# A change to a kernel

A Trainium2 kernel in raw Bass. Each change is traced through the code before it is run; then its result is given, and at the end why.

## The inputs

From the reference program:

~~~python
kernel_name = 'mk_metaformer_d1_conv_nchw256_r4_eb007f'
~~~

The reference program's inputs, by name, type and shape:

~~~text
x: float32 [2, 64, 16, 16]
L0_conv_w_qk: float32 [128, 64]
L0_conv_g_qk: float32 [128]
L0_conv_b_qk: float32 [128]
L0_conv_m_qk: float32 [128]
L0_conv_v_qk: float32 [128]
L0_conv_w_v: float32 [64, 64]
L0_conv_g_v: float32 [64]
L0_conv_b_v: float32 [64]
L0_conv_m_v: float32 [64]
L0_conv_v_v: float32 [64]
L0_conv_w_p: float32 [64, 64]
L0_conv_g_p: float32 [64]
L0_conv_b_p: float32 [64]
L0_conv_m_p: float32 [64]
L0_conv_v_p: float32 [64]
L0_ffn_Wr: float32 [64, 8]
L0_ffn_br: float32 [8]
L0_ffn_ln_g: float32 [8, 64]
L0_ffn_ln_b: float32 [8, 64]
L0_ffn_W1: float32 [8, 64, 256]
L0_ffn_b1: float32 [8, 256]
L0_ffn_W2: float32 [8, 256, 64]
L0_ffn_b2: float32 [8, 64]
~~~

## The kernel

This version passes the check below. Parts that the changes do not touch are left out, as marked.

~~~python
from contextlib import ExitStack
import numpy as np
import concourse.bass as bass
from concourse import mybir
F32 = mybir.dt.float32
F32R = mybir.dt.float32r
U32 = mybir.dt.uint32
ALU = mybir.AluOpType
ACT = mybir.ActivationFunctionType
AX = mybir.AxisListType
P = 128
B, C, N = 2, 64, 256
HEADS, HD = 8, 8
AREAS = 4
T = N // AREAS
HALVES = 2
NH = N // HALVES
AH = AREAS // HALVES
HP = HEADS // 2
E, HID = 8, 256
CH = E * HID // P
CE = HID // P
EP = E // 2
EPS_BN, EPS_C, EPS_T = 1e-5, 1e-6, 1e-5
CENTER = 0
IDENT = CENTER + P
MEAN_B = IDENT + P
MEAN_D = MEAN_B + 2
HMASK = MEAN_D + 1
IOTA = HMASK + HEADS
NEGHALF = IOTA + E
QSCALE = NEGHALF + 4
FOLD = QSCALE + 8
NCONST = FOLD + C
GAMMA, BETA, MEAN, VAR = 0, 4, 8, 12
LNG = 16
LNB = LNG + E
B2 = LNB + E
B1 = B2 + EP
BR = B1 + CH
WR = BR + E
NPAR = WR + E
H_RING, G_RING = 3, 6
LAG = 2
WARM = 12
def metaformer(nc, x_split, x_double, consts, params, wqkv, wproj, w1, w2, out):
    ctx = ExitStack()
    with ctx:
        def sb(name, shape, dt=F32):
            return ctx.enter_context(nc.sbuf_tensor(name, shape, dt))
        def sem(name):
            return ctx.enter_context(nc.semaphore(name))
        xs = sb("xs", [P, N])
        xd = sb("xd", [P, B, N])
        cst = sb("cst", [P, NCONST])
        par = sb("par", [P, NPAR])
        wq = sb("wq", [P, 3, P])
        wp = sb("wp", [P, B, P])
        w1s = sb("w1s", [P, E * HID])
        w2s = sb("w2s", [P, CH, C])
        warm = sb("warm", [P, 512])
        xc = sb("xc", [P, N])
        sq = sb("sq", [P, N])
        vare = sb("vare", [P, HALVES, B])
        rstd = sb("rstd", [P, HALVES, B])
        rstdw = sb("rstdw", [P, HALVES, B, C])
        xn = sb("xn", [P, N])
# ... lines 68 to 70 left out
        vblk = sb("vblk", [P, AREAS * HP, 32])
# ... lines 72 to 75 left out
        bnst = sb("bnst", [P, 8])
        ptot = sb("ptot", [P, 1])
        xt = sb("xt", [P, B, N])
        negmax = sb("rowmax", [P, 2, HEADS])
        sdif = sb("sdif", [P, 2, HEADS, T])
        prob = sb("prob", [P, 2, HEADS * T])
        rsum = sb("rsum", [P, AREAS, HEADS])
        rz = sb("rz", [P, AREAS, HEADS])
        rzw = sb("rzw", [P, 2, HEADS, P // HEADS])
        probT = sb("probT", [P, 2, HP, P])
        rzs = sb("rzs", [P, HALVES, AH * P])
        on = sb("on", [P, HALVES, AH, B, T])
# ... lines 88 to 92 left out
        rstdw2 = sb("rstdw2", [P, HALVES, B, P])
# ... lines 94 to 104 left out
        gateT = sb("gateT", [P, HALVES, EP, B * NH])
        w1hi = sb("w1hi", [P, E * HID], F32R)
        w1lo = sb("w1lo", [P, E * HID], F32R)
        w1g = sb("w1g", [P, 2, HID])
        cb = sb("cb", [P, CH])
        hg = sb("hg", [P, G_RING, B * NH])
        yg = sb("yg", [P, 2, B * NH])
        acc = sb("acc", [P, HALVES, B * NH])
        res = sb("res", [C, HALVES, B, NH])
        tiny = sb("tiny", [P, 1])
        bank = [ctx.enter_context(nc.psum_tensor(f"bank{i}", [P, 512], F32)) for i in range(8)]
        XC = [bank[7], bank[6]]
        VARB = [bank[5], bank[4]]
        RB = [bank[3], bank[2]]
        QP = [bank[0], bank[4]]
        KP = [bank[1], bank[5]]
        VP = [bank[7], bank[6]]
        S = [bank[0], bank[1]]
        PT = [bank[2], bank[3]]
        OT = [bank[4], bank[5]]
        RZ = bank[6]
        MISC = bank[7]
        ROUT = [bank[4], bank[5]]
        GATE = [bank[4], bank[5]]
        H = [bank[0], bank[1], bank[2]]
        Y = [bank[3], bank[6]]
        FIN = [bank[4], bank[5]]
        ident = cst[:, IDENT:IDENT + P]
        (l_xs, l_cst, l_par, l_wq, l_wp, l_xd, l_w1a, l_w1b, l_w2) = (
            sem("l_" + n) for n in ("xs", "cst", "par", "wq", "wp", "xd", "w1a", "w1b", "w2"))
# ... lines 135 to 139 left out
        (a_sq, a_q, a_v, a_p, a_pt, a_rzs, a_sq2, a_th, a_g) = (sem("a_" + n) for n in (
            "sq", "q", "v", "prob", "probT", "rzs", "sq2", "tanh", "gelu"))
        (v_xc, v_vare, v_xn, v_bn, v_kaff, v_kmask, v_ptot, v_xt, v_max, v_sub, v_sum, v_rz, v_on,
         v_x1, v_xc2, v_var2, v_xn2, v_hi, v_lo, v_lg, v_top, v_g12, v_eq, v_gate, v_gateT, v_w1lo,
         v_cb, v_yg, v_acc, v_res, v_rstdw, v_rzw, v_rstdw2) = (sem("v_" + n) for n in (
            "xc", "vare", "xn", "bn", "kaff", "kmask", "ptot", "xt", "max", "sub", "sum", "rz",
            "on", "x1", "xc2", "var2", "xn2", "hi", "lo", "lg", "top", "g12", "eq", "gate",
            "gateT", "w1lo", "cb", "yg", "acc", "res", "rstdw", "rzw", "rstdw2"))
        (g_warm, g_zero, g_rstd, g_bnr, g_kmask, g_w1hi, g_w1g, g_w1lo, g_rstd2) = (
            sem("g_" + n) for n in (
                "warm", "zero", "rstd", "bnr", "kmask", "w1hi", "w1g", "w1lo", "rstd2"))
        K_DVE = 2
        LO_POOL = 4
        block = ctx.enter_context(nc.Block())
        @block.sync
        def _(sp):
            sp.dma_start(xs[:, :], x_split).then_inc(l_xs, 16)
            sp.dma_start(par[:, :], params).then_inc(l_par, 16)
            sp.dma_start(w1s[0:C, :], w1).then_inc(l_w1a, 16)
            sp.dma_start(w1s[C:P, :], w1).then_inc(l_w1b, 16)
            for f in range(HALVES):
                sp.wait_ge(v_res, f + 1)
                sp.dma_start(out[f], res[:, f]).then_inc(stored, 16)
            sp.wait_ge(stored, 16 * HALVES)
        @block.gpsimd
        def _(pool):
# ... lines 166 to 183 left out
            def w1_g(e):
                if e >= 2:
                    pool.wait_ge(g_w1lo, e - 1)
                cols = slice(e * HID, (e + 1) * HID)
                pool.tensor_scalar(w1g[:, e % 2], w1s[:, cols], par[:, LNG + e:LNG + e + 1], 1.0,
                                   ALU.mult, ALU.mult).then_inc(g_w1g, 1)
            def w1_lo(e):
                cols = slice(e * HID, (e + 1) * HID)
                pool.wait_ge(g_w1g, e + 1)
                pool.wait_ge(g_w1hi, e + 1)
                pool.tensor_tensor(w1lo[:, cols], w1g[:, e % 2], w1hi[:, cols].bitcast(F32),
                                   ALU.subtract).then_inc(g_w1lo, 1)
            def norm2(f):
                for i in range(2):
                    pool.wait_ge(v_var2, 2 * f + i + 1)
                    pool.tensor_tensor(rstd2[:, f, i], var2[:, f, i],
                                       cst[:, NEGHALF:NEGHALF + B], ALU.pow).then_inc(g_rstd2, 1)
            for a in range(K_DVE, AREAS):
                pool.wait_ge(v_kaff, a // AH + 1)
                pool.tensor_tensor(
                    kmask[:, a], kaff[:, None, a * T:(a + 1) * T].broadcast_to((P, HEADS, T)),
                    cst[:, HMASK:HMASK + HEADS, None].broadcast_to((P, HEADS, T)), ALU.mult)\
                    .then_inc(g_kmask, 1)
            for e in range(E):
                w1_hi(e)
            w1_g(0)
            for e in range(LO_POOL):
                if e + 1 < LO_POOL:
                    w1_g(e + 1)
                w1_lo(e)
            norm2(0)
            norm2(1)
        @block.scalar
        def _(act):
            act.dma_start(cst[:, :], consts).then_inc(l_cst, 16)
            act.dma_start(wq[:, :, :], wqkv).then_inc(l_wq, 16)
            act.dma_start(wp[:, :, :], wproj).then_inc(l_wp, 16)
            act.dma_start(xd[:, :, :], x_double).then_inc(l_xd, 16)
            act.dma_start(w2s[:, :, :], w2).then_inc(l_w2, 16)
            act.wait_ge(g_warm, 1)
            act.activation(tiny[:, :], warm[:, 0:1], ACT.Exp)
            act.wait_ge(p_xc, 1)
            act.activation(sq[:, 0:NH], XC[0][:, 0:NH], ACT.Square).then_inc(a_sq, 1)
            act.wait_ge(v_xc, 1)
            act.activation(sq[:, NH:N], XC[1][:, 0:NH], ACT.Square).then_inc(a_sq, 1)
            act.wait_ge(v_bn, 5)
            act.wait_ge(g_zero, 2)
            for f in range(HALVES):
# ... lines 232 to 236 left out
                                   ACT.Identity, bias=bnst[rows, 4:5], scale=bnst[rows, 0:1])\
                        .then_inc(a_q, 1)
                act.wait_ge(p_v, f + 1)
                for h in range(2):
                    rows, cols = slice(h * T, (h + 1) * T), slice(16 * h, 16 * h + 16)
                    act.activation(vblk[rows, AH * HP * f:AH * HP * (f + 1), cols],
                                   VP[f][rows, 0:AH * P].rearrange("p (a c) -> p a c", c=32)[:, :, cols],
                                   ACT.Copy).then_inc(a_v, 1)
            def exp(a):
                act.wait_ge(v_sub, a + 1)
                if a >= 2:
                    act.wait_ge(p_t, a - 1)
                    act.wait_ge(v_sum, a - 1)
                act.activation(prob[:, a % 2, :], sdif[:, a % 2].rearrange("p h j -> p (h j)"),
                               ACT.Exp).then_inc(a_p, 1)
            def turned(a):
                act.wait_ge(p_t, a + 1)
                if a >= 2:
                    act.wait_ge(p_o, a - 1)
                act.activation(probT[:, a % 2].rearrange("p h i -> p (h i)"), PT[a % 2][:, :],
                               ACT.Copy).then_inc(a_pt, 1)
            def inverse_sums(f):
                act.wait_ge(p_rz, AH * (f + 1))
                act.activation(rzs[:, f, :], RZ[:, f * AH * P:(f + 1) * AH * P], ACT.Copy,
                               scale=bnst[:, 2:3]).then_inc(a_rzs, 1)
            def squares2(f):
                act.wait_ge(p_xc2, f + 1)
                act.activation(sq2[:, f].rearrange("p b n -> p (b n)"), MISC[:, 0:B * NH],
                               ACT.Square).then_inc(a_sq2, 1)
            def tanh(f):
                act.wait_ge(v_top, 5 * f + 5)
                act.activation(th[:, f, :], dif[:, f, :], ACT.Tanh, scale=0.5).then_inc(a_th, 1)
            def gelu(f, c):
# ... lines 270 to 275 left out
                act.activation(hg[:, n % G_RING, :], H[n % H_RING][:, 0:B * NH], ACT.Gelu,
                               bias=cb[:, c:c + 1]).then_inc(a_g, 1)
            exp(0)
            turned(0)
            exp(1)
            turned(1)
            exp(2)
            inverse_sums(0)
            turned(2)
            exp(3)
            squares2(0)
            turned(3)
            inverse_sums(1)
            act.activation(tiny[:, :], warm[:, 0:1], ACT.Gelu)
            for f in range(HALVES):
                for c in range(CH):
                    if f == 0 and c == 3:
                        squares2(1)
                    if c == 1 and f == 0:
                        tanh(0)
                    if c == 9 and f == 0:
                        tanh(1)
                    gelu(f, c)
        @block.vector
        def _(dve):
            dve.wait_ge(l_par, 16)
            dve.tensor_scalar(bnv[:, :], par[:, VAR:VAR + 4], EPS_BN, None, ALU.add).then_inc(v_bn, 1)
            dve.wait_ge(p_xc, 2)
            dve.tensor_copy(xc[:, NH:N], XC[1][:, 0:NH]).then_inc(v_xc, 1)
# ... lines 305 to 332 left out
            def k_affine(f):
                dve.wait_ge(p_k, f + 1)
                dve.tensor_scalar(kaff[:, f * NH:(f + 1) * NH], KP[f][:, 0:NH], bnst[:, 1:2],
                                  bnst[:, 5:6], ALU.mult, ALU.add).then_inc(v_kaff, 1)
            def k_masked(a):
                dve.wait_ge(v_kaff, a // AH + 1)
                dve.tensor_tensor(
                    kmask[:, a], kaff[:, None, a * T:(a + 1) * T].broadcast_to((P, HEADS, T)),
                    cst[:, HMASK:HMASK + HEADS, None].broadcast_to((P, HEADS, T)), ALU.mult)\
                    .then_inc(v_kmask, 1)
            def score_max(a):
                dve.wait_ge(p_s, a + 1)
                dve.tensor_reduce(negmax[:, a % 2, :], S[a % 2][:, :].rearrange("p (h j) -> p h j", h=HEADS),
                                  AX.X, ALU.max).then_inc(v_max, 1)
            def score_sub(a):
                dve.wait_ge(v_max, a + 1)
                if a >= 2:
                    dve.wait_ge(a_p, a - 1)
                dve.tensor_tensor(sdif[:, a % 2], S[a % 2][:, :].rearrange("p (h j) -> p h j", h=HEADS),
                                  negmax[:, a % 2, :, None].broadcast_to((P, HEADS, T)),
                                  ALU.subtract).then_inc(v_sub, 1)
            def prob_sum(a):
                dve.wait_ge(a_p, a + 1)
                dve.tensor_reduce(rsum[:, a, :], prob[:, a % 2, :].rearrange("p (h j) -> p h j", h=HEADS),
                                  AX.X, ALU.add).then_inc(v_sum, 1)
            def prob_inverse(a):
                dve.wait_ge(v_sum, a + 1)
                dve.reciprocal(rz[:, a, :], rsum[:, a, :]).then_inc(v_rz, 1)
                dve.wait_ge(v_rz, a + 1)
                if a >= 2:
                    dve.wait_ge(p_rz, a - 1)
                dve.tensor_copy(rzw[:, a % 2], rz[:, a, :, None].broadcast_to((P, HEADS, P // HEADS)))\
                    .then_inc(v_rzw, 1)
            def normalise(f):
                dve.wait_ge(p_o, AH * (f + 1))
                dve.wait_ge(a_rzs, f + 1)
                dve.tensor_tensor(on[:, f].rearrange("p a b i -> p (a b i)"), OT[f][:, 0:AH * P],
                                  rzs[:, f, :], ALU.mult).then_inc(v_on, 1)
            def residual(f):
                dve.wait_ge(p_proj, f + 1)
                dve.wait_ge(v_xt, 1)
                dve.scalar_tensor_tensor(out=x1[:, f], in0=MISC[:, 0:B * NH].rearrange("p (b n) -> p b n", b=B),
                                         scalar=bnst[:, 3:4], in1=xt[:, :, f * NH:(f + 1) * NH],
                                         op0=ALU.mult, op1=ALU.add).then_inc(v_x1, 1)
            def centred2(f):
                dve.wait_ge(a_sq2, f + 1)
                dve.tensor_copy(xc2[:, f].rearrange("p b n -> p (b n)"), MISC[:, 0:B * NH])\
                    .then_inc(v_xc2, 1)
            def variance2(f):
                dve.wait_ge(p_var2, f + 1)
                dve.tensor_scalar(var2[:, f, 0, :], ROUT[f][:, 0:B], 1.0 + EPS_T, EPS_T * EPS_T,
                                  ALU.mult, ALU.add).then_inc(v_var2, 1)
                dve.tensor_scalar(var2[:, f, 1, :], ROUT[f][:, 0:B], EPS_T, None, ALU.add)\
                    .then_inc(v_var2, 1)
            def spread2(f):
                dve.wait_ge(g_rstd2, 2 * f + 1)
                dve.tensor_copy(rstdw2[:, f], rstd2[:, f, 0, :, None].broadcast_to((P, B, P)))\
                    .then_inc(v_rstdw2, 1)
            def normed2(f):
                dve.wait_ge(p_rb2, f + 1)
                dve.wait_ge(v_xc2, f + 1)
                dve.tensor_tensor(xn2[:, f, :], xc2[:, f].rearrange("p b n -> p (b n)"),
                                  MISC[:, 0:B * NH], ALU.mult).then_inc(v_xn2, 1)
                dve.wait_ge(v_xn2, f + 1)
                dve.tensor_copy(xr[:, f, :], xn2[:, f, :]).then_inc(v_hi, 1)
                dve.wait_ge(v_hi, f + 1)
                dve.tensor_tensor(xr[C:P, f, :], xn2[C:P, f, :], xr[C:P, f, :].bitcast(F32),
                                  ALU.subtract).then_inc(v_lo, 1)
# ... lines 401 to 422 left out
            def gates(f):
# ... lines 424 to 437 left out
                dve.tensor_tensor(gate[:, :, :, :], eq[:, f, 0, :, :, None].broadcast_to((P, B, E, C)),
                                  eq[:, f, 1, :, :, None].broadcast_to((P, B, E, C)), ALU.add)\
                    .then_inc(v_gate, 1)
            def gates_turned(f, i):
                dve.wait_ge(p_gate, 2 * f + i + 1)
                dve.tensor_copy(gateT[:, f, 2 * i:2 * i + 2, :].rearrange("p e n -> p (e n)"),
                                GATE[f][:, :]).then_inc(v_gateT, 1)
            def w1_lo(e):
                cols = slice(e * HID, (e + 1) * HID)
                dve.wait_ge(g_w1hi, e + 1)
                dve.scalar_tensor_tensor(out=w1lo[:, cols], in0=w1s[:, cols],
                                         scalar=par[:, LNG + e:LNG + e + 1],
                                         in1=w1hi[:, cols].bitcast(F32), op0=ALU.mult,
                                         op1=ALU.subtract).then_inc(v_w1lo, 1)
            def mix(f, p):
                n = f * EP + p
                dve.wait_ge(p_y, f * CH + 2 * CE * (p + 1))
                dve.wait_ge(v_gateT, 2 * f + p // 2 + 1)
                dst = acc[:, f, :] if p == 0 else yg[:, p % 2, :]
                dve.scalar_tensor_tensor(out=dst, in0=Y[n % 2][:, 0:B * NH], scalar=par[:, B2 + p:B2 + p + 1],
                                         in1=gateT[:, f, p, :], op0=ALU.add, op1=ALU.mult)\
                    .then_inc(v_yg, 1)
                dve.wait_ge(v_yg, n + 1)
                if p > 0:
                    if p > 1:
                        dve.wait_ge(v_acc, f * (EP - 1) + p - 1)
                    dve.tensor_tensor(acc[:, f, :], acc[:, f, :], yg[:, p % 2, :], ALU.add)\
                        .then_inc(v_acc, 1)
# ... lines 466 to 469 left out
            k_affine(0)
            k_masked(0)
            k_affine(1)
            score_max(0)
            score_sub(0)
            k_masked(1)
            dve.wait_ge(p_pt, 1)
            dve.tensor_scalar(ptot[:, :], MISC[:, 384:385], bnst[:, 3:4], bnst[:, 7:8], ALU.mult, ALU.add)\
                .then_inc(v_ptot, 1)
            score_max(1)
            score_sub(1)
            prob_sum(0)
            prob_inverse(0)
            dve.wait_ge(l_xd, 16)
            dve.wait_ge(v_ptot, 1)
            dve.tensor_scalar(xt[:, :, :].rearrange("p b n -> p (b n)"), xd[:, :, :].rearrange("p b n -> p (b n)"),
                              ptot[:, 0:1], None, ALU.add).then_inc(v_xt, 1)
            score_max(2)
            score_sub(2)
            prob_sum(1)
            prob_inverse(1)
            dve.wait_ge(p_cb, 1)
            dve.tensor_tensor(cb[:, :], MISC[:, 400:400 + CH], par[:, B1:B1 + CH], ALU.add)\
                .then_inc(v_cb, 1)
            normalise(0)
            score_max(3)
            score_sub(3)
            residual(0)
            prob_sum(2)
            prob_inverse(2)
            variance2(0)
            centred2(0)
            prob_sum(3)
            prob_inverse(3)
            spread2(0)
            normed2(0)
            for e in range(LO_POOL, E):
                w1_lo(e)
            router(0)
            normalise(1)
            gates(0)
            residual(1)
            variance2(1)
            centred2(1)
            gates_turned(0, 0)
            gates_turned(0, 1)
            spread2(1)
            normed2(1)
            mix(0, 0)
            router(1)
            mix(0, 1)
            gates(1)
            mix(0, 2)
            gates_turned(1, 0)
            gates_turned(1, 1)
            mix(0, 3)
            result(0)
            for p in range(EP):
                mix(1, p)
            result(1)
        @block.tensor
        def _(pe):
            pe.wait_ge(g_warm, 1)
            for _ in range(WARM):
                pe.matmul(bank[0][:, :], warm[:, 0:P], warm[:, :], start=True, stop=True)
            pe.wait_ge(l_xs, 16)
            pe.wait_ge(l_cst, 16)
            for f in range(HALVES):
                pe.matmul(XC[f][:, 0:NH], cst[:, CENTER:CENTER + P], xs[:, f * NH:(f + 1) * NH],
                          start=True, stop=True).then_inc(p_xc, 1)
            for f in range(HALVES):
                pe.wait_ge(a_sq, f + 1)
                pe.matmul(VARB[f][:, 0:B], sq[:, f * NH:(f + 1) * NH], cst[:, MEAN_B:MEAN_B + B],
                          start=True, stop=True).then_inc(p_var, 1)
            for f in range(HALVES):
                pe.wait_ge(v_rstdw, f + 1)
                pe.transpose(RB[f][:, 0:NH], rstdw[:, f].rearrange("p b c -> p (b c)"), ident)\
                    .then_inc(p_rb, 1)
            pe.wait_ge(l_wq, 16)
            for f in range(HALVES):
                pe.wait_ge(v_xn, f + 1)
                x_f = xn[:, f * NH:(f + 1) * NH]
                if f == 1:
                    pe.wait_ge(v_vare, 2)
                pe.matmul(KP[f][:, 0:NH], wq[:, 1, :], x_f, start=True, stop=True).then_inc(p_k, 1)
                pe.matmul(QP[f][:, 0:NH], wq[:, 0, :], x_f, start=True, stop=True).then_inc(p_q, 1)
                if f == 0:
                    pe.wait_ge(v_xc, 2)
                    pe.wait_ge(a_sq, 2)
                for i in range(AH):
                    tok = xn[:, (AH * f + i) * T:(AH * f + i + 1) * T]
                    for h in range(2):
                        mm = pe.matmul(VP[f][h * T:(h + 1) * T, i * P:(i + 1) * P], tok, wq[:, 2, :],
                                       start=True, stop=True)
                mm.then_inc(p_v, 1)
            def scores(a):
                if a < 2:
                    pe.wait_ge(a_q, 2 * B if a == 1 and AH == 1 else B)
                    pe.wait_ge(v_kaff, 1)
                if a >= 2:
                    pe.wait_ge(a_q, 2 * B)
                    pe.wait_ge(v_sub, a - 1)
                if a < K_DVE:
                    pe.wait_ge(v_kmask, a + 1)
                else:
                    pe.wait_ge(g_kmask, a - K_DVE + 1)
                pe.matmul(S[a % 2][:, :], qblk[:, a].rearrange("p b i -> p (b i)"),
                          kmask[:, a].rearrange("p h j -> p (h j)"), start=True, stop=True)\
                    .then_inc(p_s, 1)
            def turn(a):
                pe.wait_ge(a_p, a + 1)
                if a < 2:
                    pe.wait_ge(v_xn, 2)
                else:
                    pe.wait_ge(a_pt, a - 1)
                for h in range(HP):
                    mm = pe.transpose(PT[a % 2][:, h * P:(h + 1) * P], prob[:, a % 2, h * P:(h + 1) * P], ident)
                mm.then_inc(p_t, 1)
            def attend(a):
                f, i = a // AH, a % AH
                pe.wait_ge(a_pt, a + 1)
                pe.wait_ge(a_v, 2 * (f + 1))
                if a == 0:
                    pe.wait_ge(a_q, 2 * B)
                    pe.wait_ge(v_kaff, 2)
                for h in range(HP):
                    mm = pe.matmul(OT[f][32 * h:32 * h + 32, i * P:(i + 1) * P], vblk[:, a * HP + h, :],
                                   probT[:, a % 2, h, :], start=True, stop=True)
                mm.then_inc(p_o, 1)
            def inverse_rows(a):
                f = a // AH
                pe.wait_ge(v_rzw, a + 1)
                if a == 0:
                    pe.wait_ge(a_v, 2 * HALVES)
                if a == AH:
                    pe.wait_ge(a_rzs, 1)
                pe.transpose(RZ[:, a * P:(a + 1) * P], rzw[:, a % 2].rearrange("p h r -> p (h r)"), ident).then_inc(p_rz, 1)
            def shift_of_v():
                pe.wait_ge(l_wp, 16)
                pe.wait_ge(v_bn, 5)
                pe.wait_ge(a_v, 2)
                pe.matmul(MISC[:, 384:385], wp[:, 0, :], bnst[:, 6:7], start=True, stop=True)\
                    .then_inc(p_pt, 1)
            def expert_bias(c0, c1):
                if c0 == 0:
                    pe.wait_ge(l_w1a, 16)
                    pe.wait_ge(l_w1b, 16)
                    pe.wait_ge(v_ptot, 1)
                for c in range(c0, c1):
                    e = c // CE
                    mm = pe.matmul(MISC[:, 400 + c:401 + c], w1s[:, c * P:(c + 1) * P],
                                   par[:, LNB + e:LNB + e + 1], start=True, stop=True)
                if c1 == CH:
                    mm.then_inc(p_cb, 1)
            def project(f):
                pe.wait_ge(v_on, f + 1)
                if f == 0:
                    pe.wait_ge(v_cb, 1)
                else:
                    pe.wait_ge(v_xn2, 1)
                for b in range(B):
                    mm = pe.matmul(MISC[:, b * NH:(b + 1) * NH], wp[:, b, :], on[:, f, :, b, :],
                                   start=True, stop=True)
                mm.then_inc(p_proj, 1)
            def centre2(f):
                pe.wait_ge(v_x1, f + 1)
                pe.matmul(MISC[:, 0:B * NH], cst[:, CENTER:CENTER + P],
                          x1[:, f].rearrange("p b n -> p (b n)"), start=True, stop=True).then_inc(p_xc2, 1)
            def var2_rows(f):
                pe.wait_ge(a_sq2, f + 1)
                for b in range(B):
                    mm = pe.matmul(ROUT[f][:, b:b + 1], sq2[:, f, b, :], cst[:, MEAN_D:MEAN_D + 1],
                                   start=True, stop=True)
                mm.then_inc(p_var2, 1)
            def spread2(f):
                pe.wait_ge(v_rstdw2, f + 1)
                pe.wait_ge(v_xc2, f + 1)
                for b in range(B):
                    mm = pe.transpose(MISC[:, b * NH:(b + 1) * NH], rstdw2[:, f, b, :], ident)
                mm.then_inc(p_rb2, 1)
            def logits(f):
                pe.wait_ge(v_xc2, f + 1)
                pe.wait_ge(v_var2, 2 * f + 2)
                for b in range(B):
                    mm = pe.matmul(ROUT[f][:, 64 + b * E:64 + (b + 1) * E], xc2[:, f, b, :],
                                   par[:, WR:WR + E], start=True, stop=True)
                mm.then_inc(p_lg, 1)
            def gate_rows(f, i):
                if i == 0:
                    pe.wait_ge(v_gate, f + 1)
                else:
                    pe.wait_ge(v_gateT, 2 * f + 1)
                for p in range(2 * i, 2 * i + 2):
                    for b in range(B):
                        mm = pe.transpose(GATE[f][:, ((p % 2) * B + b) * NH:((p % 2) * B + b + 1) * NH],
                                          gate[:, b, 2 * p:2 * p + 2, :].rearrange("p e c -> p (e c)"), ident)
                mm.then_inc(p_gate, 1)
            def hidden(f, c):
                n = f * CH + c
                e = c // CE
                if f == 0 and c % CE == 0:
                    pe.wait_ge(g_w1hi, e + 1)
                    if e < LO_POOL:
                        pe.wait_ge(g_w1lo, e + 1)
                    else:
                        pe.wait_ge(v_w1lo, e - LO_POOL + 1)
                if c == 0:
                    pe.wait_ge(v_lo, f + 1)
                if n >= H_RING:
                    pe.wait_ge(a_g, n - H_RING + 1)
# ... lines 680 to 697 left out
            def sum_rows(f):
                pe.wait_ge(v_acc, (EP - 1) * (f + 1))
                pe.wait_ge(v_gateT, 2 * f + 2)
                pe.matmul(FIN[f][0:C, 0:B * NH], cst[:, FOLD:FOLD + C], acc[:, f, :], start=True, stop=True)\
                    .then_inc(p_fin, 1)
            scores(0)
            scores(1)
            shift_of_v()
            turn(0)
            expert_bias(0, 4)
            scores(2)
            attend(0)
            inverse_rows(0)
            expert_bias(4, 10)
            turn(1)
            expert_bias(10, CH)
            scores(3)
            attend(1)
            inverse_rows(1)
            turn(2)
            project(0)
            attend(2)
            inverse_rows(2)
            centre2(0)
            turn(3)
            var2_rows(0)
            attend(3)
            inverse_rows(3)
            logits(0)
            spread2(0)
            between = {
                (0, 1): [lambda: project(1)],
                (0, 2): [lambda: centre2(1), lambda: gate_rows(0, 0)],
                (0, 3): [lambda: var2_rows(1), lambda: gate_rows(0, 1)],
                (0, 5): [lambda: logits(1), lambda: spread2(1)],
                (0, 12): [lambda: gate_rows(1, 0)],
                (0, 14): [lambda: gate_rows(1, 1)],
                (1, 4): [lambda: sum_rows(0)],
            }
            steps = [(f, c) for f in range(HALVES) for c in range(CH)]
# ... lines 738 to 744 left out
                expert_out(*step)
            sum_rows(1)
def shape_constants():
    c = np.zeros((P, NCONST), np.float32)
    row = np.arange(P)
    same = row[:, None] // C == row[None, :] // C
    c[:, CENTER:CENTER + P] = np.eye(P) - same / C
    c[:, IDENT:IDENT + P] = np.eye(P)
    c[:, MEAN_B:MEAN_B + B] = (row[:, None] // C == np.arange(B)) / C
    c[:, MEAN_D] = 1.0 / P
    c[:, HMASK:HMASK + HEADS] = (row[:, None] % C) // HD == np.arange(HEADS)
    c[:, IOTA:IOTA + E] = np.arange(E)
    c[:, NEGHALF:NEGHALF + 4] = -0.5
    c[:, QSCALE:QSCALE + 8] = 1.0
    c[:, [QSCALE, QSCALE + 4]] = HD ** -0.5
    c[:, FOLD:FOLD + C] = row[:, None] % C == np.arange(C)
    return c
def kernel(**inputs):
    import concourse.bacc as bacc
    from concourse.bass_utils import run_bass_kernel_spmd
    a = {k.replace("L0_", ""): np.asarray(v) for k, v in inputs.items()}
    x = a["x"].reshape(B, C, N)
    split = lambda v: np.tile(v, 2)
    head = lambda v: np.repeat(v.reshape(HEADS, 1, HD), B, 1).reshape(P)
    par = np.zeros((P, NPAR), np.float32)
# ... lines 770 to 775 left out
    par[:, LNG:LNG + E] = np.tile(a["ffn_ln_g"].T, (2, 1))
# ... lines 777 to 781 left out
    wqkv = np.zeros((B, C, 3, P), np.float32)
    wproj = np.zeros((HEADS, B, HD, B, 2, C), np.float32)
# ... lines 784 to 788 left out
        for copy in range(2):
            wproj[:, b, :, b, copy, :] = a["conv_w_p"].T.reshape(HEADS, HD, C)
    wqkv[:, :, 2, :] = wv.reshape(B, C, P)
    arrays = {
        "x_split": x.reshape(P, N),
        "x_double": np.tile(x.transpose(1, 0, 2), (2, 1, 1)),
        "consts": shape_constants(),
        "params": par,
        "wqkv": wqkv.reshape(P, 3, P),
        "wproj": wproj.reshape(P, B, P),
# ... lines 799 to 803 left out
    aps = [nc.dram_tensor(k, v.shape, F32, kind="ExternalInput").ap() for k, v in arrays.items()]
    out = nc.dram_tensor("out", (HALVES, C, B, NH), F32, kind="ExternalOutput").ap()
# ... lines 806 to 810 left out
~~~

## The check

Each version is built for the chip and then run in the instruction-level simulator with its race detector on. The run must end, and the outputs must be finite and agree with the reference within bounds. A version can fail by a data race, a semaphore race, a deadlock, NaN or inf, wrong values, a read of memory that it has not written, or a refusal by the build. The simulator fills memory that was never written with NaN and refuses most reads of bytes that still belong to an earlier tile.

## Change 1, to the kernel above

~~~diff
--- before.py
+++ after.py
@@ -4,6 +4,7 @@
 from concourse import mybir
 F32 = mybir.dt.float32
 F32R = mybir.dt.float32r
+BF16 = mybir.dt.bfloat16
 U32 = mybir.dt.uint32
 ALU = mybir.AluOpType
 ACT = mybir.ActivationFunctionType
@@ -22,10 +23,10 @@
 CE = HID // P
 EP = E // 2
 EPS_BN, EPS_C, EPS_T = 1e-5, 1e-6, 1e-5
-CENTER = 0
-IDENT = CENTER + P
-MEAN_B = IDENT + P
-MEAN_D = MEAN_B + 2
+CENTER = N
+MEAN_B = CENTER + P
+IDENT = 0
+MEAN_D = IDENT + P
 HMASK = MEAN_D + 1
 IOTA = HMASK + HEADS
 NEGHALF = IOTA + E
@@ -42,7 +43,8 @@
 NPAR = WR + E
 H_RING, G_RING = 3, 6
 LAG = 2
-WARM = 12
+NORM2_AT = 5
+WARM = 6
 def metaformer(nc, x_split, x_double, consts, params, wqkv, wproj, w1, w2, out):
     ctx = ExitStack()
     with ctx:
@@ -50,7 +52,7 @@
             return ctx.enter_context(nc.sbuf_tensor(name, shape, dt))
         def sem(name):
             return ctx.enter_context(nc.semaphore(name))
-        xs = sb("xs", [P, N])
+        xs = sb("xs", [P, N + P + B])
         xd = sb("xd", [P, B, N])
         cst = sb("cst", [P, NCONST])
         par = sb("par", [P, NPAR])
@@ -58,7 +60,7 @@
         wp = sb("wp", [P, B, P])
         w1s = sb("w1s", [P, E * HID])
         w2s = sb("w2s", [P, CH, C])
-        warm = sb("warm", [P, 512])
+        warm = sb("warm", [P, 512], BF16)
         xc = sb("xc", [P, N])
         sq = sb("sq", [P, N])
         vare = sb("vare", [P, HALVES, B])
@@ -76,12 +78,12 @@
         bnst = sb("bnst", [P, 8])
         ptot = sb("ptot", [P, 1])
         xt = sb("xt", [P, B, N])
-        negmax = sb("rowmax", [P, 2, HEADS])
+        rowmax = sb("rowmax", [P, 2, HEADS])
         sdif = sb("sdif", [P, 2, HEADS, T])
         prob = sb("prob", [P, 2, HEADS * T])
         rsum = sb("rsum", [P, AREAS, HEADS])
         rz = sb("rz", [P, AREAS, HEADS])
-        rzw = sb("rzw", [P, 2, HEADS, P // HEADS])
+        rzw = sb("rzw", [P, AREAS, HEADS, P // HEADS])
         probT = sb("probT", [P, 2, HP, P])
         rzs = sb("rzs", [P, HALVES, AH * P])
         on = sb("on", [P, HALVES, AH, B, T])
@@ -140,23 +142,26 @@
         (a_sq, a_q, a_v, a_p, a_pt, a_rzs, a_sq2, a_th, a_g) = (sem("a_" + n) for n in (
             "sq", "q", "v", "prob", "probT", "rzs", "sq2", "tanh", "gelu"))
         (v_xc, v_vare, v_xn, v_bn, v_kaff, v_kmask, v_ptot, v_xt, v_max, v_sub, v_sum, v_rz, v_on,
-         v_x1, v_xc2, v_var2, v_xn2, v_hi, v_lo, v_lg, v_top, v_g12, v_eq, v_gate, v_gateT, v_w1lo,
+         v_x1, v_xc2, v_var2, v_xn2, v_hi, v_lo, v_lg, v_top, v_g12, v_eq, v_gate, v_gateT,
          v_cb, v_yg, v_acc, v_res, v_rstdw, v_rzw, v_rstdw2) = (sem("v_" + n) for n in (
             "xc", "vare", "xn", "bn", "kaff", "kmask", "ptot", "xt", "max", "sub", "sum", "rz",
             "on", "x1", "xc2", "var2", "xn2", "hi", "lo", "lg", "top", "g12", "eq", "gate",
-            "gateT", "w1lo", "cb", "yg", "acc", "res", "rstdw", "rzw", "rstdw2"))
+            "gateT", "cb", "yg", "acc", "res", "rstdw", "rzw", "rstdw2"))
         (g_warm, g_zero, g_rstd, g_bnr, g_kmask, g_w1hi, g_w1g, g_w1lo, g_rstd2) = (
             sem("g_" + n) for n in (
                 "warm", "zero", "rstd", "bnr", "kmask", "w1hi", "w1g", "w1lo", "rstd2"))
-        K_DVE = 2
-        LO_POOL = 4
         block = ctx.enter_context(nc.Block())
         @block.sync
         def _(sp):
             sp.dma_start(xs[:, :], x_split).then_inc(l_xs, 16)
             sp.dma_start(par[:, :], params).then_inc(l_par, 16)
+            sp.dma_start(cst[:, :], consts).then_inc(l_cst, 16)
+            sp.dma_start(wq[:, :, :], wqkv).then_inc(l_wq, 16)
             sp.dma_start(w1s[0:C, :], w1).then_inc(l_w1a, 16)
             sp.dma_start(w1s[C:P, :], w1).then_inc(l_w1b, 16)
+            sp.dma_start(wp[:, :, :], wproj).then_inc(l_wp, 16)
+            sp.dma_start(xd[:, :, :], x_double).then_inc(l_xd, 16)
+            sp.dma_start(w2s[:, :, :], w2).then_inc(l_w2, 16)
             for f in range(HALVES):
                 sp.wait_ge(v_res, f + 1)
                 sp.dma_start(out[f], res[:, f]).then_inc(stored, 16)
@@ -198,7 +203,7 @@
                     pool.wait_ge(v_var2, 2 * f + i + 1)
                     pool.tensor_tensor(rstd2[:, f, i], var2[:, f, i],
                                        cst[:, NEGHALF:NEGHALF + B], ALU.pow).then_inc(g_rstd2, 1)
-            for a in range(K_DVE, AREAS):
+            for a in range(1, AREAS, 2):
                 pool.wait_ge(v_kaff, a // AH + 1)
                 pool.tensor_tensor(
                     kmask[:, a], kaff[:, None, a * T:(a + 1) * T].broadcast_to((P, HEADS, T)),
@@ -206,20 +211,13 @@
                     .then_inc(g_kmask, 1)
             for e in range(E):
                 w1_hi(e)
-            w1_g(0)
-            for e in range(LO_POOL):
-                if e + 1 < LO_POOL:
-                    w1_g(e + 1)
+                w1_g(e)
                 w1_lo(e)
-            norm2(0)
+                if e == NORM2_AT:
+                    norm2(0)
             norm2(1)
         @block.scalar
         def _(act):
-            act.dma_start(cst[:, :], consts).then_inc(l_cst, 16)
-            act.dma_start(wq[:, :, :], wqkv).then_inc(l_wq, 16)
-            act.dma_start(wp[:, :, :], wproj).then_inc(l_wp, 16)
-            act.dma_start(xd[:, :, :], x_double).then_inc(l_xd, 16)
-            act.dma_start(w2s[:, :, :], w2).then_inc(l_w2, 16)
             act.wait_ge(g_warm, 1)
             act.activation(tiny[:, :], warm[:, 0:1], ACT.Exp)
             act.wait_ge(p_xc, 1)
@@ -237,11 +235,13 @@
                                    ACT.Identity, bias=bnst[rows, 4:5], scale=bnst[rows, 0:1])\
                         .then_inc(a_q, 1)
                 act.wait_ge(p_v, f + 1)
-                for h in range(2):
-                    rows, cols = slice(h * T, (h + 1) * T), slice(16 * h, 16 * h + 16)
-                    act.activation(vblk[rows, AH * HP * f:AH * HP * (f + 1), cols],
-                                   VP[f][rows, 0:AH * P].rearrange("p (a c) -> p a c", c=32)[:, :, cols],
-                                   ACT.Copy).then_inc(a_v, 1)
+                for i in range(AH):
+                    for h in range(2):
+                        rows, cols = slice(h * T, (h + 1) * T), slice(16 * h, 16 * h + 16)
+                        a = AH * f + i
+                        act.activation(vblk[rows, HP * a:HP * (a + 1), cols],
+                                       VP[f][i * T:(i + 1) * T, 0:P].rearrange("p (a c) -> p a c", c=32)[:, :, cols],
+                                       ACT.Copy).then_inc(a_v, 1)
             def exp(a):
                 act.wait_ge(v_sub, a + 1)
                 if a >= 2:
@@ -256,7 +256,7 @@
                 act.activation(probT[:, a % 2].rearrange("p h i -> p (h i)"), PT[a % 2][:, :],
                                ACT.Copy).then_inc(a_pt, 1)
             def inverse_sums(f):
-                act.wait_ge(p_rz, AH * (f + 1))
+                act.wait_ge(p_rz, f + 1)
                 act.activation(rzs[:, f, :], RZ[:, f * AH * P:(f + 1) * AH * P], ACT.Copy,
                                scale=bnst[:, 2:3]).then_inc(a_rzs, 1)
             def squares2(f):
@@ -276,25 +276,22 @@
                 act.activation(hg[:, n % G_RING, :], H[n % H_RING][:, 0:B * NH], ACT.Gelu,
                                bias=cb[:, c:c + 1]).then_inc(a_g, 1)
             exp(0)
+            exp(1)
             turned(0)
-            exp(1)
             turned(1)
             exp(2)
             inverse_sums(0)
+            exp(3)
             turned(2)
-            exp(3)
             squares2(0)
             turned(3)
             inverse_sums(1)
             act.activation(tiny[:, :], warm[:, 0:1], ACT.Gelu)
+            pieces = {(0, 4): lambda: tanh(0), (0, 5): lambda: squares2(1), (0, 13): lambda: tanh(1)}
             for f in range(HALVES):
                 for c in range(CH):
-                    if f == 0 and c == 3:
-                        squares2(1)
-                    if c == 1 and f == 0:
-                        tanh(0)
-                    if c == 9 and f == 0:
-                        tanh(1)
+                    if (f, c) in pieces:
+                        pieces[f, c]()
                     gelu(f, c)
         @block.vector
         def _(dve):
@@ -342,27 +339,27 @@
                     .then_inc(v_kmask, 1)
             def score_max(a):
                 dve.wait_ge(p_s, a + 1)
-                dve.tensor_reduce(negmax[:, a % 2, :], S[a % 2][:, :].rearrange("p (h j) -> p h j", h=HEADS),
+                dve.tensor_reduce(rowmax[:, a % 2, :], S[a % 2][:, :].rearrange("p (h j) -> p h j", h=HEADS),
                                   AX.X, ALU.max).then_inc(v_max, 1)
             def score_sub(a):
                 dve.wait_ge(v_max, a + 1)
                 if a >= 2:
                     dve.wait_ge(a_p, a - 1)
                 dve.tensor_tensor(sdif[:, a % 2], S[a % 2][:, :].rearrange("p (h j) -> p h j", h=HEADS),
-                                  negmax[:, a % 2, :, None].broadcast_to((P, HEADS, T)),
+                                  rowmax[:, a % 2, :, None].broadcast_to((P, HEADS, T)),
                                   ALU.subtract).then_inc(v_sub, 1)
             def prob_sum(a):
                 dve.wait_ge(a_p, a + 1)
                 dve.tensor_reduce(rsum[:, a, :], prob[:, a % 2, :].rearrange("p (h j) -> p h j", h=HEADS),
                                   AX.X, ALU.add).then_inc(v_sum, 1)
-            def prob_inverse(a):
-                dve.wait_ge(v_sum, a + 1)
-                dve.reciprocal(rz[:, a, :], rsum[:, a, :]).then_inc(v_rz, 1)
-                dve.wait_ge(v_rz, a + 1)
-                if a >= 2:
-                    dve.wait_ge(p_rz, a - 1)
-                dve.tensor_copy(rzw[:, a % 2], rz[:, a, :, None].broadcast_to((P, HEADS, P // HEADS)))\
-                    .then_inc(v_rzw, 1)
+            def prob_inverse(f):
+                areas = slice(AH * f, AH * (f + 1))
+                dve.wait_ge(v_sum, AH * (f + 1))
+                dve.reciprocal(rz[:, areas, :], rsum[:, areas, :]).then_inc(v_rz, 1)
+                dve.wait_ge(v_rz, f + 1)
+                dve.tensor_copy(rzw[:, areas].rearrange("p a h r -> p (a h) r"),
+                                rz[:, areas, :].rearrange("p a h -> p (a h)")[:, :, None]
+                                .broadcast_to((P, AH * HEADS, P // HEADS))).then_inc(v_rzw, 1)
             def normalise(f):
                 dve.wait_ge(p_o, AH * (f + 1))
                 dve.wait_ge(a_rzs, f + 1)
@@ -442,13 +439,6 @@
                 dve.wait_ge(p_gate, 2 * f + i + 1)
                 dve.tensor_copy(gateT[:, f, 2 * i:2 * i + 2, :].rearrange("p e n -> p (e n)"),
                                 GATE[f][:, :]).then_inc(v_gateT, 1)
-            def w1_lo(e):
-                cols = slice(e * HID, (e + 1) * HID)
-                dve.wait_ge(g_w1hi, e + 1)
-                dve.scalar_tensor_tensor(out=w1lo[:, cols], in0=w1s[:, cols],
-                                         scalar=par[:, LNG + e:LNG + e + 1],
-                                         in1=w1hi[:, cols].bitcast(F32), op0=ALU.mult,
-                                         op1=ALU.subtract).then_inc(v_w1lo, 1)
             def mix(f, p):
                 n = f * EP + p
                 dve.wait_ge(p_y, f * CH + 2 * CE * (p + 1))
@@ -470,56 +460,52 @@
             k_affine(0)
             k_masked(0)
             k_affine(1)
+            k_masked(2)
             score_max(0)
+            score_max(1)
             score_sub(0)
-            k_masked(1)
+            score_sub(1)
             dve.wait_ge(p_pt, 1)
             dve.tensor_scalar(ptot[:, :], MISC[:, 384:385], bnst[:, 3:4], bnst[:, 7:8], ALU.mult, ALU.add)\
                 .then_inc(v_ptot, 1)
-            score_max(1)
-            score_sub(1)
             prob_sum(0)
-            prob_inverse(0)
             dve.wait_ge(l_xd, 16)
             dve.wait_ge(v_ptot, 1)
             dve.tensor_scalar(xt[:, :, :].rearrange("p b n -> p (b n)"), xd[:, :, :].rearrange("p b n -> p (b n)"),
                               ptot[:, 0:1], None, ALU.add).then_inc(v_xt, 1)
+            prob_sum(1)
+            prob_inverse(0)
             score_max(2)
-            score_sub(2)
-            prob_sum(1)
-            prob_inverse(1)
             dve.wait_ge(p_cb, 1)
             dve.tensor_tensor(cb[:, :], MISC[:, 400:400 + CH], par[:, B1:B1 + CH], ALU.add)\
                 .then_inc(v_cb, 1)
+            score_sub(2)
             normalise(0)
             score_max(3)
+            residual(0)
             score_sub(3)
-            residual(0)
             prob_sum(2)
-            prob_inverse(2)
+            centred2(0)
             variance2(0)
-            centred2(0)
             prob_sum(3)
-            prob_inverse(3)
+            prob_inverse(1)
             spread2(0)
             normed2(0)
-            for e in range(LO_POOL, E):
-                w1_lo(e)
+            normalise(1)
             router(0)
-            normalise(1)
+            residual(1)
             gates(0)
-            residual(1)
+            gates_turned(0, 0)
+            centred2(1)
             variance2(1)
-            centred2(1)
-            gates_turned(0, 0)
             gates_turned(0, 1)
+            mix(0, 0)
             spread2(1)
             normed2(1)
-            mix(0, 0)
+            mix(0, 1)
             router(1)
-            mix(0, 1)
+            mix(0, 2)
             gates(1)
-            mix(0, 2)
             gates_turned(1, 0)
             gates_turned(1, 1)
             mix(0, 3)
@@ -533,14 +519,14 @@
             for _ in range(WARM):
                 pe.matmul(bank[0][:, :], warm[:, 0:P], warm[:, :], start=True, stop=True)
             pe.wait_ge(l_xs, 16)
+            for f in range(HALVES):
+                pe.matmul(XC[f][:, 0:NH], xs[:, CENTER:CENTER + P], xs[:, f * NH:(f + 1) * NH],
+                          start=True, stop=True).then_inc(p_xc, 1)
+            for f in range(HALVES):
+                pe.wait_ge(a_sq, f + 1)
+                pe.matmul(VARB[f][:, 0:B], sq[:, f * NH:(f + 1) * NH], xs[:, MEAN_B:MEAN_B + B],
+                          start=True, stop=True).then_inc(p_var, 1)
             pe.wait_ge(l_cst, 16)
-            for f in range(HALVES):
-                pe.matmul(XC[f][:, 0:NH], cst[:, CENTER:CENTER + P], xs[:, f * NH:(f + 1) * NH],
-                          start=True, stop=True).then_inc(p_xc, 1)
-            for f in range(HALVES):
-                pe.wait_ge(a_sq, f + 1)
-                pe.matmul(VARB[f][:, 0:B], sq[:, f * NH:(f + 1) * NH], cst[:, MEAN_B:MEAN_B + B],
-                          start=True, stop=True).then_inc(p_var, 1)
             for f in range(HALVES):
                 pe.wait_ge(v_rstdw, f + 1)
                 pe.transpose(RB[f][:, 0:NH], rstdw[:, f].rearrange("p b c -> p (b c)"), ident)\
@@ -556,11 +542,7 @@
                 if f == 0:
                     pe.wait_ge(v_xc, 2)
                     pe.wait_ge(a_sq, 2)
-                for i in range(AH):
-                    tok = xn[:, (AH * f + i) * T:(AH * f + i + 1) * T]
-                    for h in range(2):
-                        mm = pe.matmul(VP[f][h * T:(h + 1) * T, i * P:(i + 1) * P], tok, wq[:, 2, :],
-                                       start=True, stop=True)
+                mm = pe.matmul(VP[f][:, 0:P], x_f, wq[:, 2, :], start=True, stop=True)
                 mm.then_inc(p_v, 1)
             def scores(a):
                 if a < 2:
@@ -569,10 +551,7 @@
                 if a >= 2:
                     pe.wait_ge(a_q, 2 * B)
                     pe.wait_ge(v_sub, a - 1)
-                if a < K_DVE:
-                    pe.wait_ge(v_kmask, a + 1)
-                else:
-                    pe.wait_ge(g_kmask, a - K_DVE + 1)
+                pe.wait_ge(g_kmask if a % 2 else v_kmask, a // 2 + 1)
                 pe.matmul(S[a % 2][:, :], qblk[:, a].rearrange("p b i -> p (b i)"),
                           kmask[:, a].rearrange("p h j -> p (h j)"), start=True, stop=True)\
                     .then_inc(p_s, 1)
@@ -588,7 +567,7 @@
             def attend(a):
                 f, i = a // AH, a % AH
                 pe.wait_ge(a_pt, a + 1)
-                pe.wait_ge(a_v, 2 * (f + 1))
+                pe.wait_ge(a_v, 2 * AH * (f + 1))
                 if a == 0:
                     pe.wait_ge(a_q, 2 * B)
                     pe.wait_ge(v_kaff, 2)
@@ -596,18 +575,19 @@
                     mm = pe.matmul(OT[f][32 * h:32 * h + 32, i * P:(i + 1) * P], vblk[:, a * HP + h, :],
                                    probT[:, a % 2, h, :], start=True, stop=True)
                 mm.then_inc(p_o, 1)
-            def inverse_rows(a):
-                f = a // AH
-                pe.wait_ge(v_rzw, a + 1)
-                if a == 0:
-                    pe.wait_ge(a_v, 2 * HALVES)
-                if a == AH:
+            def inverse_rows(f):
+                pe.wait_ge(v_rzw, f + 1)
+                if f == 0:
+                    pe.wait_ge(a_v, 2 * AH * HALVES)
+                else:
                     pe.wait_ge(a_rzs, 1)
-                pe.transpose(RZ[:, a * P:(a + 1) * P], rzw[:, a % 2].rearrange("p h r -> p (h r)"), ident).then_inc(p_rz, 1)
+                for a in range(AH * f, AH * (f + 1)):
+                    mm = pe.transpose(RZ[:, a * P:(a + 1) * P], rzw[:, a].rearrange("p h r -> p (h r)"), ident)
+                mm.then_inc(p_rz, 1)
             def shift_of_v():
                 pe.wait_ge(l_wp, 16)
                 pe.wait_ge(v_bn, 5)
-                pe.wait_ge(a_v, 2)
+                pe.wait_ge(a_v, 2 * AH)
                 pe.matmul(MISC[:, 384:385], wp[:, 0, :], bnst[:, 6:7], start=True, stop=True)\
                     .then_inc(p_pt, 1)
             def expert_bias(c0, c1):
@@ -633,7 +613,7 @@
                 mm.then_inc(p_proj, 1)
             def centre2(f):
                 pe.wait_ge(v_x1, f + 1)
-                pe.matmul(MISC[:, 0:B * NH], cst[:, CENTER:CENTER + P],
+                pe.matmul(MISC[:, 0:B * NH], xs[:, CENTER:CENTER + P],
                           x1[:, f].rearrange("p b n -> p (b n)"), start=True, stop=True).then_inc(p_xc2, 1)
             def var2_rows(f):
                 pe.wait_ge(a_sq2, f + 1)
@@ -669,10 +649,7 @@
                 e = c // CE
                 if f == 0 and c % CE == 0:
                     pe.wait_ge(g_w1hi, e + 1)
-                    if e < LO_POOL:
-                        pe.wait_ge(g_w1lo, e + 1)
-                    else:
-                        pe.wait_ge(v_w1lo, e - LO_POOL + 1)
+                    pe.wait_ge(g_w1lo, e + 1)
                 if c == 0:
                     pe.wait_ge(v_lo, f + 1)
                 if n >= H_RING:
@@ -703,35 +680,33 @@
             scores(0)
             scores(1)
             shift_of_v()
+            expert_bias(0, 8)
             turn(0)
-            expert_bias(0, 4)
             scores(2)
+            turn(1)
+            expert_bias(8, CH)
             attend(0)
-            inverse_rows(0)
-            expert_bias(4, 10)
-            turn(1)
-            expert_bias(10, CH)
             scores(3)
             attend(1)
-            inverse_rows(1)
+            inverse_rows(0)
             turn(2)
             project(0)
+            turn(3)
+            centre2(0)
             attend(2)
-            inverse_rows(2)
-            centre2(0)
-            turn(3)
             var2_rows(0)
             attend(3)
-            inverse_rows(3)
+            inverse_rows(1)
             logits(0)
             spread2(0)
             between = {
-                (0, 1): [lambda: project(1)],
-                (0, 2): [lambda: centre2(1), lambda: gate_rows(0, 0)],
-                (0, 3): [lambda: var2_rows(1), lambda: gate_rows(0, 1)],
-                (0, 5): [lambda: logits(1), lambda: spread2(1)],
-                (0, 12): [lambda: gate_rows(1, 0)],
-                (0, 14): [lambda: gate_rows(1, 1)],
+                (0, 2): [lambda: project(1)],
+                (0, 4): [lambda: centre2(1)],
+                (0, 6): [lambda: var2_rows(1), lambda: gate_rows(0, 0)],
+                (0, 7): [lambda: logits(1), lambda: gate_rows(0, 1)],
+                (0, 9): [lambda: spread2(1)],
+                (0, 14): [lambda: gate_rows(1, 0)],
+                (0, 15): [lambda: gate_rows(1, 1)],
                 (1, 4): [lambda: sum_rows(0)],
             }
             steps = [(f, c) for f in range(HALVES) for c in range(CH)]
@@ -745,12 +720,13 @@
                 expert_out(*step)
             sum_rows(1)
 def shape_constants():
-    c = np.zeros((P, NCONST), np.float32)
     row = np.arange(P)
     same = row[:, None] // C == row[None, :] // C
-    c[:, CENTER:CENTER + P] = np.eye(P) - same / C
+    first = np.zeros((P, P + B), np.float32)
+    first[:, 0:P] = np.eye(P) - same / C
+    first[:, P:P + B] = (row[:, None] // C == np.arange(B)) / C
+    c = np.zeros((P, NCONST), np.float32)
     c[:, IDENT:IDENT + P] = np.eye(P)
-    c[:, MEAN_B:MEAN_B + B] = (row[:, None] // C == np.arange(B)) / C
     c[:, MEAN_D] = 1.0 / P
     c[:, HMASK:HMASK + HEADS] = (row[:, None] % C) // HD == np.arange(HEADS)
     c[:, IOTA:IOTA + E] = np.arange(E)
@@ -758,7 +734,7 @@
     c[:, QSCALE:QSCALE + 8] = 1.0
     c[:, [QSCALE, QSCALE + 4]] = HD ** -0.5
     c[:, FOLD:FOLD + C] = row[:, None] % C == np.arange(C)
-    return c
+    return first, c
 def kernel(**inputs):
     import concourse.bacc as bacc
     from concourse.bass_utils import run_bass_kernel_spmd
@@ -789,10 +765,11 @@
         for copy in range(2):
             wproj[:, b, :, b, copy, :] = a["conv_w_p"].T.reshape(HEADS, HD, C)
     wqkv[:, :, 2, :] = wv.reshape(B, C, P)
+    first, rest = shape_constants()
     arrays = {
-        "x_split": x.reshape(P, N),
+        "x_split": np.concatenate([x.reshape(P, N), first], 1),
         "x_double": np.tile(x.transpose(1, 0, 2), (2, 1, 1)),
-        "consts": shape_constants(),
+        "consts": rest,
         "params": par,
         "wqkv": wqkv.reshape(P, 3, P),
         "wproj": wproj.reshape(P, B, P),
~~~

### Trace

1. The hunks in order:
- BF16 added; CENTER=256 and MEAN_B=384 now index `xs`; IDENT=0, MEAN_D=128 index `cst`. WARM 6, NORM2_AT 5.
- `xs` becomes [P, 386], `warm` bf16, `negmax` renamed `rowmax`, `rzw` four areas instead of two.
- Semaphore `v_w1lo`, K_DVE and LO_POOL go; five DMAs move from `act` to `sp`.
- Pool: kmask for a=1,3; w1 loop does hi, g, lo per expert; `norm2(0)` after e=5.
- ACT: V copies per (i,h); `inverse_sums` waits `p_rz` f+1; exp/turned reordered; tanh/squares2 placement.
- DVE: `prob_inverse(f)` per half, DVE `w1_lo` removed, main order changed.
- PE: `l_cst` wait later, one V matmul per half, new kmask waits, `a_v` counts, `inverse_rows(f)`, new order and `between`.
- Host: `first` appended to x_split.

2. Constants and layout. `first` is [128, 130], so x_split is 256+130=386 wide, equal to `N + P + B`. `xs[:, CENTER:CENTER + P]` is columns 256..383 and MEAN_B is 384..385. All three matmuls that use them follow `pe.wait_ge(l_xs, 16)`. In `cst`, columns 0..127 are the identity, 128 is MEAN_D, and the rest follow by the same sums in host and kernel. Every printed use of CENTER and MEAN_B was moved to `xs`.

3. Does a reader of `cst` lose an order it had? Formerly `p_xc` implied `l_cst`; now PE waits `l_cst` only before the RB transposes. PE readers (`ident`, MEAN_D, FOLD) come after. Pool and DVE read NEGHALF, QSCALE and HMASK, and their first reads lie in left-out lines 166-183 and 305-332. In the printed code, `v_xn` follows `p_rb`, which follows PE's `l_cst`, and `p_k` follows `v_xn`; kmask after `v_kaff` and `norm2` after `v_var2` are thus ordered. The early pow reads on Pool cannot be seen. The batch-norm one starts from `v_bn` 1, which depends on `l_par` alone, so an order through PE would not have served it unless it sits behind another wait. This stays an open, unseen point.

4. `warm` as bf16: `warm[:, 0:P]` against `warm[:, :]` is 128 by 512 into `bank[0]`, fp32 PSUM, one full bank. All PE operands have the same dtype. ACT reads `warm[:, 0:1]` after `g_warm`. Legal. The later writer of bank0 is PE itself (QP[0]).

5. V path. The one matmul `VP[f][:, 0:P]` with `x_f` stationary puts token i*64+t of the half in partition i*64+t. ACT reads `VP[f][i * T:(i + 1) * T, 0:P]` viewed [64, 4, 32], columns 16h..16h+15, and writes `vblk[rows, 4a:4a+4, cols]`, also [64, 4, 16]. The old row h*64+t, column i*128+c held the same value. Starts are partitions 0 or 64. `a_v` rises 4 per half: `attend` waits 4 or 8, `shift_of_v` 4 (bank7 is VP[0]), `inverse_rows(0)` 8 (bank6 is VP[1]). These counts are exact.

6. kmask. DVE makes a=0,2 (`v_kmask` 1,2), Pool makes a=1,3 (`g_kmask` 1,2). `scores(a)` waits a//2+1 on the matching semaphore: 1,1,2,2. Pool waits `v_kaff` 1 for a=1 and 2 for a=3; DVE `k_masked(2)` waits 2 after `k_affine(1)`. Closed.

7. Score buffers. DVE runs max0, max1, sub0, sub1. Can `scores(2)` overwrite S[0], or `score_max(2)` overwrite rowmax slot 0, early? It waits `p_s` 3; `scores(2)` waits `v_sub` 1, so sub0 is over. `scores(3)` waits `v_sub` 2 for bank1. `score_sub(2)` waits `a_p` 1 for sdif slot 0. `exp(2)` waits `p_t` 1 and `v_sum` 1 for prob slot 0, `exp(3)` 2 and 2.

8. `prob_inverse(f)`: waits `v_sum` 2 or 4, reciprocal of [P,2,8], then `v_rz` f+1 before the copy. The destination [P,16,16] matches the broadcast [P,16,16]. Four rzw areas mean no reuse, so the removed `p_rz` wait has nothing to protect. `inverse_rows(0)` fills RZ 0..255, one increment; `inverse_sums(0)` waits 1. `inverse_rows(1)` waits `a_rzs` 1, so PE does not write bank6 while ACT reads it.

9. Deadlock in the attention stage. PE: scores 0,1, shift, bias 0-7 (needs `v_ptot`, which DVE gives after sub1 and `p_pt`), turn0, scores2, turn1 (`a_p` 2 from exp1), bias to 15 giving `p_cb`. ACT exp2 needs `v_sub` 3, which DVE reaches after `p_cb`. attend0, scores3, attend1, inverse_rows0 need `a_pt` 2 and `v_rzw` 1, both before that. ACT inverse_sums0 then frees `normalise(0)`. turn2 needs `a_p` 3; project0 needs `v_on` 1. DVE residual0 gets `p_proj` 1, then sub3; ACT exp3; PE turn3. centre2(0) has `v_x1`. ACT turned2, squares2(0); DVE centred2(0). attend2 needs `a_pt` 3, var2_rows0 `a_sq2` 1. DVE variance2(0), prob_sum(3), prob_inverse(1); PE attend3 and inverse_rows1 follow. No cycle.

10. Bank reuse there: ROUT[0] is OT[0]'s bank4, released by `v_on` 1 waited in `project(0)`. MISC: `centre2(0)` waits `v_x1`; ACT squares then DVE copy are serial by `a_sq2`; `spread2(0)` waits `v_xc2`. `project(1)` waits `v_xn2` 1. H banks 0-2 were freed through `a_p` 4 and `a_pt` 3; bank3 through `a_pt` 4.

11. Pool weights. For e >= 2, `w1_g(e)` waits `g_w1lo` e-1, met by lo of e-2, which precedes it; for each e, `w1_lo(e)` waits `g_w1g` and `g_w1hi` e+1. `g_w1lo` reaches 8, and `hidden` waits e+1 for all experts. `norm2(0)` at e=5 waits `v_var2` 1,2, which come before any `hidden`. `norm2(1)` waits 3,4, which come at PE step (0,6), where only expert 3 or lower is needed. Pool can reach e=7 without PE's `hidden` steps.

12. Expert stage. (0,2) project(1) waits `v_on` 2: DVE runs normalise(1) before router(0). (0,4) centre2(1) waits `v_x1` 2, before gates(0). ACT (0,4) tanh(0) follows router(0); (0,5) squares2(1) needs `p_xc2` 2. (0,6) var2_rows(1), then gate_rows(0,0) needing `v_gate` 1. DVE gates_turned(0,0), centred2(1), variance2(1) precede gates_turned(0,1), and PE's logits(1) wants centred2(1) and variance2(1). (0,9) spread2(1) follows mix(0,0), which needs `p_y` 4.

13. The tight one: (0,14) `gate_rows(1, 0)` waits `v_gate` 2, and DVE runs gates(1) after mix(0,2), which needs `p_y` 12, that is `expert_out(0, 11)`. The step loop is partly left out; with LAG = 2 that output follows step 13, ahead of 14. ACT tanh(1) before gelu 13 needs router(1), which follows mix(0,1), `p_y` 8. (0,15) waits `v_gateT` 3, given after gates(1). sum_rows(0) at (1,4) needs mix(0,3), `p_y` 16, due at (1,1). No cycle on the printed constants.

14. GATE[1] on bank5 is written after router(1) has finished with ROUT[1]. Y[1] on bank6 first appears for chunk 4, after `project(1)`, whose `v_on` 2 implies `a_rzs` 2.

15. No printed line fails. The riskiest access is the early read of `cst` on Pool, unseen; the riskiest printed one is `vblk` from the new VP layout, closed by `act.wait_ge(p_v, f + 1)` and the `a_v` counts of 4 and 8. The forecast is a pass, with the moved `l_cst` wait as the remaining doubt.

Verdict before the run: it passes the check (chance of passing: 80 in 100).

### Result

The version passed the check.

## Why change 1 passed

A near version deadlocked:

~~~text
DeadlockException: Deadlock detected!
simulate(): machine quiescent with 13 timeline(s) still parked — deadlock:
  Core 0: DVE waits for PE, PE waits for DVE.
  Core 0: DVE is stuck at I-482 (EventSemaphore, just before kernel.py:447): p_y (Sem129) is 14 and must be >= 16. PE I-799 (Matmult, kernel.py:673) would add 1, but comes 7 instructions after I-790, where PE is stuck; 17 more instructions would add to it.
  Core 0: PE is stuck at I-790 (Matmult, kernel.py:644): v_gateT (Sem164) is 2 and must be >= 3. DVE I-488 (TensorCopy, kernel.py:440) would add 1, but comes 4 instructions after I-482, where DVE is stuck; 1 more instruction would add to it.
[cut]
~~~

From that version to this one:

~~~diff
--- before.py
+++ after.py
@@ -507,7 +507,7 @@
             mix(0, 2)
             gates(1)
-            mix(0, 3)
             gates_turned(1, 0)
             gates_turned(1, 1)
+            mix(0, 3)
             result(0)
             for p in range(EP):
~~~

The place where the near version broke is the end of half 0, where DVE and PE feed each other in program order. PE runs `gate_rows(1, 1)` at `(0, 15)`, ahead of the last two half-0 outputs. It waits `pe.wait_ge(v_gateT, 2 * f + 1)`, that is 3, so `gates_turned(1, 0)` must be finished. `mix(0, 3)` waits `dve.wait_ge(p_y, f * CH + 2 * CE * (p + 1))`, that is 16, so all sixteen outputs of half 0 are needed.

The kernel therefore holds because DVE issues `gates_turned(1, 0)` and `gates_turned(1, 1)` before `mix(0, 3)`. The turns wait only for `p_gate` 3 and 4. `gate_rows(1, 0)` supplies 3 once `gates(1)` has raised `v_gate` to 2, and `gate_rows(1, 1)` then supplies 4.

The near version differs only in putting `mix(0, 3)` first. Its message names the pair: DVE stuck with `p_y` 14 of 16, PE stuck with `v_gateT` 2 of 3, the increment each one needs lying behind the other's wait. The rule comes from the code and the message: an engine stuck at a wait does not reach its later increments. The kernel before the change also put both turns ahead of `mix(0, 3)`. A chip was not run.

The trace in hindsight. The forecast was right. Step 13 decided it, but only partly. It found the place and the right counts: `v_gateT` 3 for `(0, 15)` and `p_y` 16 for `mix(0, 3)`. Its reason, "given after gates(1)", also fits the near version, where `gates_turned(1, 0)` follows `gates(1)` yet is blocked behind `mix(0, 3)`. The order of the turns and `mix(0, 3)` was not stated.

Step 3 misstates its ground: it says that in the printed code `v_xn` follows `p_rb`, and no printed line waits on `p_rb`. The order it wants for `p_k` holds anyway, because PE issues that matmul after its own `pe.wait_ge(l_cst, 16)`.

Steps 3, 11, 12, 13 and 14 lean on left-out lines: the early `cst` reads, `w1_hi`, the step loop with `expert_out`, and `router`. The near version's `p_y` of 14 at `gate_rows(1, 1)` agrees with step 13's reading of `LAG`. The pass settles the `cst` doubt for the simulator only.

To carry over. When engine programs are reordered around mutual waits, check for each wait that the other engine's producing instruction does not sit behind a wait needing a later increment from this engine; here, compare `mix(0, 3)` and `gates_turned(1, 0)` on DVE with `gate_rows(1, 1)` and the last two outputs on PE.
